# A change to a kernel

A Trainium2 kernel in raw Bass. Each change is traced through the code before it is run; then its result is given, and at the end why.

## The inputs

The reference program's inputs, by name, type and shape:

~~~text
x: float32 [100000, 64]
src: int32 [25000]
dst: int32 [25000]
edge_attr_32: float32 [25000, 32]
edge_weight: float32 [25000]
L0_gnn_W1: float32 [64, 128]
L0_gnn_b1: float32 [128]
L0_gnn_W2: float32 [128, 64]
L0_gnn_b2: float32 [64]
L1_gnn_W1: float32 [64, 128]
L1_gnn_b1: float32 [128]
L1_gnn_W2: float32 [128, 64]
L1_gnn_b2: float32 [64]
L2_gnn_W: float32 [64, 64]
L2_gnn_attn_l: float32 [64]
L2_gnn_attn_r: float32 [64]
L2_gnn_bias: float32 [64]
L3_gnn_mW1: float32 [160, 128]
L3_gnn_mb1: float32 [128]
L3_gnn_mW2: float32 [128, 64]
L3_gnn_mb2: float32 [64]
L3_gnn_uW1: float32 [128, 128]
L3_gnn_ub1: float32 [128]
L3_gnn_uW2: float32 [128, 64]
L3_gnn_ub2: float32 [64]
~~~

## The kernel

This version passes the check below. Parts that the changes do not touch are left out, as marked.

~~~python
from contextlib import ExitStack
import concourse.bass as bass
from concourse import mybir
F32 = mybir.dt.float32
I32 = mybir.dt.int32
ALU = mybir.AluOpType
ACT = mybir.ActivationFunctionType
AX_X = mybir.AxisListType.X
N = 100000
E = 25000
D = 64
DE = 32
H = 128
R = 125
# ... lines 15 to 17 left out
TC = 4
CH = R * TC
CW = TC * D
NT = E // R
NC = E // CH
# ... lines 23 to 29 left out
        self.sem, self.base = sem, base
# ... lines 31 to 33 left out
def at_least(eng, sem, value):
    if isinstance(value, int) and value <= 0:
        return
    if isinstance(sem, Shared):
        sem, value = sem.sem, value + sem.base
    eng.wait_ge(sem, value)
def build(nc, t, out):
    ctx = ExitStack()
    with ctx:
        def sb(name, shape, dt=F32):
            return ctx.enter_context(nc.sbuf_tensor(name, shape, dt))
        def sem(name):
            return ctx.enter_context(nc.semaphore(name))
# ... lines 47 to 53 left out
        t1_d = dram("t1_x1", (2 * E, D))
        t2_d = dram("t2_h2", (2 * E, D))
        t3_d = dram("t3_x2", (2 * E, D))
        t4_d = dram("t4_x3", (2 * E, D))
# ... lines 58 to 60 left out
        z_d = dram("z_cols", (NC, D + 2, CH))
        decay_d = dram("decay_row", (NC, CH))
        ex_d = dram("ex_row", (NC, CH))
        x3f_d = dram("x3_filled", (NC, D, CH))
# ... lines 65 to 69 left out
        w_top = [sb(f"w_top{s}", [128, H]) for s in range(3)]
        w_bot = [sb(f"w_bot{s}", [128, H]) for s in range(3)]
        w_dn = [sb(f"w_dn{s}", [H, 128]) for s in range(3)]
        b_up = sb("b_up", [H, 3])
        b_dn = sb("b_dn", [128, 3])
        b_row = sb("b_row", [128, 4, D])
# ... lines 76 to 93 left out
        d0_t = sb("d0_t", [R, NT])
        d1_t = sb("d1_t", [R, NT])
# ... lines 96 to 129 left out
        h2_r_all = [sb(f"h2_r{i}", [128, BW]) for i in range(2)]
        h2_r = [b[0:R, :] for b in h2_r_all]
# ... lines 132 to 137 stand in the diff
        sq_b = sb("sq_b", [R, BW])
        ss = [sb(f"ss{i}", [R, TB]) for i in range(2)]
# ... lines 140 to 148 left out
        l_a = [sb(f"l_a{i}", [R, TC * 128]) for i in range(4)]
        l_b = [sb(f"l_b{i}", [R, CW]) for i in range(4)]
# ... lines 151 to 154 left out
        l_up = [b[:, 0:CH] for b in x3_r_all + x4_r_all]
        l_ea = [b[:, 0:CH] for b in h0_r_all + h2_r_all]
# ... lines 157 to 168 stand in the diff
        zero1 = sb("zero1", [128, 1])
        bank = [ctx.enter_context(nc.psum_tensor(f"bank{i}", [128, 512], F32)) for i in range(4)]
        pair = [ctx.enter_context(nc.psum_tensor(f"pair{i}", [128, 2, 512], F32)) for i in range(2)]
# ... lines 172 to 184 left out
        Cn = sems("chain", "rowsT xT up hid dn res resT h0 h0b h2 h2b sq ssum std rstd"
# ... lines 186 to 210 left out
        edge_loads = [(dst_c[:, 1:CH + 1], dst2), (dst_c[1:NC, 0:1], dst2[0:NC - 1, CH - 1:CH]),
                      (dst_c[0:NC - 1, CH + 1:CH + 2], dst2[1:NC, 0:1]),
                      (ew_c[:, :], t["edge_weight"].rearrange("(c j) -> c j", j=CH)),
# ... lines 214 to 220 stand in the diff
        MS = (LAST + 5) // 2
        UNITS = 6 * MS
        W0 = NB // 2
        def unit(m, u):
            q, pos = u // 3, u % 3
            real = (not isinstance(m, int)) or 0 <= 6 * m + u < UNITS
# ... lines 227 to 244 left out
        def half(buf):
            return buf[:, :].rearrange("p (k f) -> p k f", f=128)[:, :, 0:D]
        def n_view(ap):
            return ap.rearrange("p (j f) -> p j f", f=D)
        def spread(col, n):
            return col.unsqueeze(2).to_broadcast([R, n, D])
        def row_bias(i, n):
            return b_row[0:R, i, :].unsqueeze(1).to_broadcast([R, n, D])
        def chunk_slots(slot, eng):
            for k in range(8):
                slot(k, k % 4, k // 4, True, k > 0)
            with eng.Fori(2, NC // 4, 1) as j:
                for q in range(4):
                    slot(j * 4 + q, q, j, True, True)
# ... lines 259 to 264 stand in the diff
        def level_sems(names, twice=()):
            made = {}
            for name in names.split():
                if name not in shared:
                    shared[name], counted[name] = sem(f"level_{name}"), 0
                made[name] = Shared(shared[name], counted[name])
                counted[name] += NC * (2 if name in twice else 1)
            return made
        def in_turn(name, n, per_chunk):
            made = []
            for r in range(n):
                key = f"{name}{r}"
                if key not in shared:
                    shared[key], counted[key] = sem(f"level_{key}"), 0
# ... lines 279 to 285 stand in the diff
        LE = level_sems("msg agg aggT den den2 rden t1 t2 t3 sq ssum std rstd rows", twice=("msg",))
        LF = level_sems("msg msgT fill")
        LG = level_sems("srcT scol up hid dn msg agg up2 hid2 dn2 t1 t2 sq ssum std rstd rows")
        LD["c"], LD["ct"], LD["ca"] = sem("score_steps"), sem("score_transposes"), sem("score_exp")
        A_ld, A_st = in_turn("ld", 4, 48), in_turn("st", 4, 16)
        B_ld, B_ga, B_st = in_turn("ld", 4, 32), in_turn("ga", 4, 64), in_turn("st", 4, 16)
        C_ld, C_ga, C_st = in_turn("ld", 4, 48), in_turn("ga", 4, 64), in_turn("st", 4, 16)
        D_ld, D_ga, D_st = in_turn("ld", 4, 16), in_turn("ga", 4, 64), in_turn("zst", 2, 16)
        G_ld, G_st = in_turn("ld", 4, 64), in_turn("st", 4, 16)
        F_ld, F_st = in_turn("ld", 4, 32), in_turn("zst", 2, 16)
        M_ld, M_ga, M_sc = in_turn("ld", 4, 80), in_turn("ga", 4, 64), in_turn("sc", 2, 64)
        s_ones = sem("gat_ones_row")
        def all_stored(eng, st, k_total=NC, n=4):
# ... lines 299 to 301 left out
        def _(sp):
# ... lines 303 to 373 left out
            sp.wait_ge(s_ones, N_ONES)
            sp.wait_ge(s_rows, 32)
            for r in range(2):
                sp.wait_ge([P["xds0"], P["xds1"]][r], 16 * len(range(r, NI, 2)))
# ... lines 378 to 384 stand in the diff
                        for s in used:
                            at_least(sp, s, k - 3)
                    for to, frm in pairs:
                        sp.dma_start(to, frm).then_inc(ld[q].sem, 16)
                def st_chunk(k, q):
                    to, frm = where(k, q)
                    at_least(sp, done, k + 1)
# ... lines 392 to 408 stand in the diff
            def v4(ap):
# ... lines 410 to 426 stand in the diff
            sp.dma_start(s1_c[:, 1, :], z_d[:, D + 1, :]).then_inc(s_rows, 16)
            sp.wait_ge(LD["c"], D_ROWS)
            sp.dma_start(decay_d, s2_c[:, 0, :]).then_inc(s_rows, 16)
            sp.dma_start(ex_d, s2_c[:, 1, :]).then_inc(s_rows, 16)
            sp.wait_ge(s_rows, 96)
# ... lines 432 to 445 stand in the diff
                if not first:
                    at_least(sp, LG["rows"], k - 3)
                for to, frm in [(l_in[q][D:128, :], x3f_d[k]), (l_up[q][D:128, :], x3f_d[k]),
                                (l_ea[q][0:DE, :], t["edge_attr_cols"].rearrange("f (c j) -> c f j", j=CH)[k]),
                                (l_k[q][0:D, :], bc(keep_d, k, D)), (v4(l_b[q][:, :]), rows_of(t4_d)[k])]:
# ... lines 451 to 620 left out
        def _(pe):
            T = nc.tensor
# ... lines 623 to 634 left out
            for a, what in enumerate(order):
                for k in range(TC):
                    mm = turn(bank[a % 4][0:R, k * NC:(k + 1) * NC], what[:, k * R:(k + 1) * R], NC, R)
# ... lines 638 to 644 left out
            def slot(m, u):
                a = unit(m, u + 1)
                if a.real:
                    if a.stage == 0 and not (isinstance(a.i, int) and a.i >= LAST):
                        pe.wait_ge([Cn["in0"], Cn["in1"]][a.par], (m + (u + 1) // 3 // 2) * 16 + 16
                                   if not isinstance(m, int) else 16 * (a.i // 2 + 1))
                    if a.stage == 1:
                        at_least(pe, Cn["rows"], a.n - 4 if not isinstance(a.n, int) or a.i >= 2 else 0)
                    if a.stage == 2:
                        at_least(pe, Cn["rows2"], a.i - 1)
                    at_least(pe, Cn["xT"], a.n)
                    for k in range(4):
                        mm = turn(bank[0][:, k * R:(k + 1) * R], rows_in[a.stage][a.par][:, 128 * k:128 * k + 128], R, 128)
                    mm.then_inc(Cn["rowsT"], 1)
                a = unit(m, u)
                if a.real:
                    pe.wait_ge(Cn["xT"], a.n + 1)
                    at_least(pe, Cn["hid"], a.n - 1)
                    T.matmul(pair[a.b2][:, 0, 0:CH], w_top[a.stage][:, :], xT[a.b3][:, :], start=True, stop=True)
                    T.matmul(pair[a.b2][:, 1, 0:CH], w_bot[a.stage][:, :], xT[a.b3][:, :], start=True, stop=True)\
                     .then_inc(Cn["up"], 1)
                a = unit(m, u - 2)
                if a.real:
                    pe.wait_ge(Cn["res"], a.n + 1)
                    at_least(pe, Cn["rows"], a.n - 1)
                    for k in range(4):
                        to, columns = bank[2 + a.b2][0:R, 128 * k:128 * k + 128], rT[a.b2][:, k * R:(k + 1) * R]
                        if a.stage == 0:
                            mm = T.matmul(to, columns, cmat[:, :], start=True, stop=True)
                        else:
                            mm = turn(to, columns, 128, R)
                    mm.then_inc(Cn["resT"], 1)
                a = unit(m, u - 1)
                if a.real:
                    pe.wait_ge(Cn["hid"], a.n + 1)
                    at_least(pe, Cn["res"], a.n)
                    T.matmul(bank[1][0:D, 0:CH], w_dn[a.stage][:, 0:D], hid[a.b2][:, 0, :], start=True, stop=True)
                    T.matmul(bank[1][D:128, 0:CH], w_dn[a.stage][:, 0:D], hid[a.b2][:, 1, :], start=True, stop=True)\
                     .then_inc(Cn["dn"], 1)
# ... lines 684 to 690 stand in the diff
                return mm
            def cols_to_tiles(dst, src):
                for k in range(TC):
                    mm = turn(dst[0:R, k * 128:(k + 1) * 128], src[:, k * R:(k + 1) * R], 128, R)
                return mm
            def down_rows(dst, h, w):
                for k in range(TC):
                    mm = T.matmul(dst[0:R, 128 * k:128 * k + 128], h[:, k * R:(k + 1) * R], w[:, :], start=True, stop=True)
# ... lines 699 to 748 stand in the diff
                if front:
                    at_least(pe, LC["msg"], k + 1)
                    at_least(pe, LC["agg"], k)
                    tiles_to_cols(MT, m_r[p]).then_inc(LC["msgT"].sem, 1)
                    at_least(pe, LC["agg"], k + 1)
                    at_least(pe, LC["t2"], k)
                    cols_to_tiles(AT, agg[p]).then_inc(LC["aggT"].sem, 1)
            chunk_slots(slot_c, pe)
            at_least(pe, LC["rows"], NC)
            def slot_d(k, q, h, front, back):
                p = q % 2
                if front:
# ... lines 761 to 763 left out
                    tiles_to_cols(MT, m_r[p]).then_inc(LD["lkyT"].sem, 1)
                if back:
                    kb, qb, hb, pb = before(k, q, h)
                    at_least(pe, LD["col"], kb + 1)
                    at_least(pe, LD["zc"], kb)
                    T.matmul(HT[0:128, 0:CH], gat_w[:, :], lxT[pb][:, :], start=True, stop=True).then_inc(LD["zx"].sem, 1)
            chunk_slots(slot_d, pe)
            summaries(1, LD["c"], D_SUM1, LD["ct"])
            pe.wait_ge(LD["c"], D_CARRY1)
            turn(bank[3][0:NC, 128:129], carry_r[0:1, 1:NC + 1], 1, NC).then_inc(LD["ct"], 1)
            summaries(1, LD["c"], D_SUM2, LD["ct"])
            pe.wait_ge(LD["c"], D_CARRY2)
# ... lines 776 to 782 left out
                    cols_to_tiles(AT, agg[p]).then_inc(LE["aggT"].sem, 1)
# ... lines 784 to 790 left out
                    tiles_to_cols(MT, m_r[p]).then_inc(LF["msgT"].sem, 1)
            chunk_slots(slot_f, pe)
            at_least(pe, LF["fill"], NC)
            def slot_m(k, q, h, front, back):
# ... lines 795 to 799 left out
                if back:
                    kb, qb, hb, pb = before(k, q, h)
# ... lines 802 to 809 left out
                    T.matmul(HT[:, 0:CH], w_edge[:, :], l_ea[q][:, :], start=False, stop=True).then_inc(LG["up"].sem, 1)
# ... lines 811 to 817 left out
                    T.matmul(XT[0:D, 0:CH], w_msg2[:, :], lhid[p][:, :], start=True, stop=True).then_inc(LG["dn"].sem, 1)
            chunk_slots(slot_m, pe)
        @block.scalar
        def _(act):
            A = nc.scalar
# ... lines 823 to 827 left out
            def root(dst, src):
                return A.activation(dst, src, ACT.Sqrt, bias=eps[0:R, :], scale=1.0 / D)
            def slot(m, u):
                a = unit(m, u + 1)
                if a.real:
                    act.wait_ge(Cn["rowsT"], a.n + 1)
                    at_least(act, Cn["res"], a.n - 2)
                    A.activation(xT[a.b3][:, :], bank[0][:, 0:CH], ACT.Copy).then_inc(Cn["xT"], 1)
                a = unit(m, u - 5)
                if a.real and a.stage == 1:
                    act.wait_ge(Cn["ssum2"], a.i + 1)
                    at_least(act, Cn["rstd2"], a.i)
                    root(sd_b[:, :], ss_b[:, :]).then_inc(Cn["std2"], 1)
                a = unit(m, u - 3)
                if a.real:
                    at_least(act, Cn["rstd"], a.n - 1)
                    act.wait_ge(Cn["ssum"], a.n + 1)
                    root(sd[a.b2][:, :], ss[a.b2][:, :]).then_inc(Cn["std"], 1)
                a = unit(m, u)
                if a.real:
                    act.wait_ge(Cn["up"], a.n + 1)
                    at_least(act, Cn["dn"], a.n - 1)
                    A.activation(hid[a.b2][:, :, :], pair[a.b2][:, :, 0:CH], ACT.Relu,
                                 bias=b_up[:, a.stage:a.stage + 1]).then_inc(Cn["hid"], 1)
                a = unit(m, u - 2)
                if a.real:
                    at_least(act, Cn["ssum"], a.n - 1)
                    act.wait_ge(Cn["resT"], a.n + 1)
                    A.activation(sq[a.b2][:, :], bank[2 + a.b2][0:R, :], ACT.Square).then_inc(Cn["sq"], 1)
                a = unit(m, u - 3)
                if a.real and a.stage == 1:
                    act.wait_ge(Cn["y"], a.i + 1)
                    at_least(act, Cn["ssum2"], a.i)
                    A.activation(sq_b[:, :], y_r[:, :], ACT.Square).then_inc(Cn["sq2"], 1)
            node_slots(slot, act, [(1, MS - 1)], [MS - 1])
# ... lines 863 to 904 stand in the diff
            chunk_slots(slot_c, act)
            def slot_d(k, q, h, front, back):
                p = q % 2
                if front:
                    at_least(act, LD["lkyT"], k + 1)
                    at_least(act, LD["zx"], k - 1)
                    A.activation(lxT[p][:, :], MT[:, 0:CH], ACT.Copy).then_inc(LD["col"].sem, 1)
                if back:
                    kb, qb, hb, pb = before(k, q, h)
# ... lines 914 to 918 left out
                    A.activation(zx[pb][:, :], HT[0:D + 2, 0:CH], ACT.Copy).then_inc(LD["zc"].sem, 1)
            at_least(act, LC["rows"], NC)
            chunk_slots(slot_d, act)
            act.wait_ge(LD["c"], D_EXP)
            A.activation(s2_c[:, :, :], s3_c[:, :, :], ACT.Exp).then_inc(LD["ca"], 1)
# ... lines 924 to 927 left out
            def slot_m(k, q, h, front, back):
# ... lines 929 to 933 left out
                if back:
                    kb, qb, hb, pb = before(k, q, h)
# ... lines 936 to 941 left out
                    A.activation(lhid[p][:, :], HT[:, 0:CH], ACT.Relu, bias=b_msg[:, :]).then_inc(LG["hid"].sem, 1)
                    at_least(act, LG["dn"], k + 1)
                    at_least(act, LG["agg"], k - 3)
                    A.activation(l_m[q][0:D, :], XT[0:D, 0:CH], ACT.Identity, bias=b_msg2[:, :]).then_inc(LG["msg"].sem, 1)
# ... lines 946 to 951 left out
        def _(dve):
# ... lines 953 to 958 left out
            def prep(ins):
                c[1] += 1
                ins.then_inc(s_prep, 1)
                dve.wait_ge(s_prep, c[1])
# ... lines 963 to 1016 left out
            V.tensor_copy(in_tiles(d0_t[:, :]), tiled(0)).then_inc(s_c, 1)
            V.tensor_copy(in_tiles(d1_t[:, :]), tiled(1)).then_inc(s_c, 1)
# ... lines 1019 to 1024 left out
            V.tensor_copy(info_r[:, :, 1], d0_t[:, :]).then_inc(s_c, 1)
            V.tensor_copy(info_r[:, :, 2], d1_t[:, :]).then_inc(s_c, 1)
# ... lines 1027 to 1029 left out
            def centre(view, n, width, m):
                prep(V.tensor_reduce(m, view, AX_X, ALU.add))
                prep(V.tensor_scalar(m, m, -1.0 / width, None, ALU.mult))
                prep(V.tensor_tensor(view, view, m.unsqueeze(2).to_broadcast([128, n, width]), ALU.add))
            centre(b_row[:, :, :], 4, D, mean6[:, 0:4])
            for s in range(3):
                centre(w_dn[s][:, 0:D].unsqueeze(1), 1, D, mean6[:, 4 + s:5 + s])
            prep(V.memset(cmat[:, :], 0.0))
            for half_of in (slice(0, D), slice(D, 128)):
# ... lines 1039 to 1044 stand in the diff
            centre(gat_raw[:, :].unsqueeze(1), 1, D, mean6[:, 7:8])
            prep(V.tensor_copy(gat_w[0:D, 0:D], gat_raw[0:D, :]))
            for s, i in enumerate((0, 1, 3)):
                prep(V.tensor_copy(b_two[:, s, 0:D], b_row[:, i, :]))
                prep(V.tensor_copy(b_two[:, s, D:128], b_row[:, i, :]))
            assert c[1] == PREP_TWO
# ... lines 1051 to 1061 left out
            def slot_of(mode):
                def slot(m, u):
# ... lines 1064 to 1074 left out
                        V.tensor_reduce(ss[a.b2][:, :], n_view(sq[a.b2][:, :]), AX_X, ALU.add).then_inc(Cn["ssum"], 1)
# ... lines 1076 to 1170 left out
            step(V.tensor_tensor(w0_t[:, :], w0_t[:, :], gfl[:, :], ALU.mult))
            step(V.tensor_tensor(gidx[:, :], w0_t[:, :], gbase[:, :], ALU.add))
# ... lines 1173 to 1180 stand in the diff
            for buf in l_ea + l_a + g_row + m_r + u_r + agg:
                V.memset(buf[:, :], 0.0).then_inc(s_ones, 1)
            dve.wait_ge(s_ones, N_ONES)
            def v4(ap):
                return ap.rearrange("p (k f) -> p k f", f=D)
            def tile_scalar(tt, k):
                return tt[:, bass.ds(k * TC, TC)].unsqueeze(2).to_broadcast([R, TC, D])
            def finish(S, kb, qb, hb, val, st):
                at_least(dve, S["sq"], kb + 1)
                V.tensor_reduce(lss[:, :], v4(lsq[:, :]), AX_X, ALU.add).then_inc(S["ssum"].sem, 1)
                at_least(dve, S["std"], kb + 1)
                V.reciprocal(lrs[:, :], lsd[:, :]).then_inc(S["rstd"].sem, 1)
                at_least(dve, S["rstd"], kb + 1)
                if st is not None:
                    at_least(dve, st[qb], hb * 16)
                V.tensor_tensor(v4(n_r[qb][:, :]), v4(val), spread(lrs[:, :], TC), ALU.mult).then_inc(S["rows"].sem, 1)
            def scan(S, k, q, data, width, name_done, first, msg_sem):
                at_least(dve, msg_sem, k + 1)
                init = 0.0 if first else agg[(q - 1) % 2][0:width, CH - 1:CH]
                V.tensor_tensor_scan(agg[q % 2][0:width, :], l_k[q][0:width, :], data, init,
                                     ALU.mult, ALU.add).then_inc(name_done.sem, 1)
# ... lines 1202 to 1260 stand in the diff
                p = q % 2
                if front:
                    at_least(dve, C_ga[q], h * 64 + 64)
                    at_least(dve, LC["msgT"], k - 1)
                    V.tensor_tensor(half(m_r[p]), half(g_row[q]), tile_scalar(w1_t, k), ALU.mult)\
                     .then_inc(LC["msg"].sem, 1)
                    at_least(dve, C_ld[q], h * 48 + 48)
                if back:
                    kb, qb, hb, pb = before(k, q, h)
                    V.tensor_tensor(v4(v_r[:, :]), half(l_a[qb]), tile_scalar(d1_t, kb), ALU.mult).then_inc(LC["t1"].sem, 1)
# ... lines 1271 to 1273 left out
                    V.tensor_tensor(v4(w_r[:, :]), v4(v_r[:, :]), ATv, ALU.add).then_inc(LC["t2"].sem, 1)
                    at_least(dve, LC["t2"], kb + 1)
                    V.tensor_tensor(v4(v_r[:, :]), v4(w_r[:, :]), tile_scalar(d1_t, kb), ALU.mult).then_inc(LC["t3"].sem, 1)
                    at_least(dve, LC["t3"], kb + 1)
                    V.tensor_tensor(w_r[:, :], v_r[:, :], l_b[qb][:, :], ALU.add).then_inc(LC["t4"].sem, 1)
                    at_least(dve, LC["t4"], kb + 1)
                    V.tensor_tensor(v4(w_r[:, :]), v4(w_r[:, :]), row_bias(1, TC), ALU.add).then_inc(LC["t5"].sem, 1)
# ... lines 1281 to 1297 left out
                                           ALU.mult, ALU.max).then_inc(LD["lky2"].sem, 1)
# ... lines 1299 to 1345 left out
            def slot_g(k, q, h, front, back):
                if front:
                    at_least(dve, G_ld[q], h * 64 + 64)
                    V.tensor_tensor(l_z[q][0:D, :], l_z[q][0:D, :], l_m[q][0:D, :], ALU.mult).then_inc(LE["msg"].sem, 1)
                    V.tensor_copy(l_z[q][D:D + 1, :], l_m[q][D:D + 1, :]).then_inc(LE["msg"].sem, 1)
# ... lines 1351 to 1355 left out
                                         ALU.mult, ALU.add).then_inc(LE["agg"].sem, 1)
                if back:
                    kb, qb, hb, pb = before(k, q, h)
# ... lines 1359 to 1365 left out
                    V.tensor_tensor(v4(v_r[:, :]), AT65[:, :, 0:D], spread(lden[:, :], TC), ALU.mult).then_inc(LE["t1"].sem, 1)
                    at_least(dve, LE["t1"], kb + 1)
                    at_least(dve, LE["rows"], kb)
                    V.tensor_tensor(w_r[:, :], v_r[:, :], l_b[qb][:, :], ALU.add).then_inc(LE["t2"].sem, 1)
                    at_least(dve, LE["t2"], kb + 1)
                    V.tensor_tensor(v4(w_r[:, :]), v4(w_r[:, :]), row_bias(2, TC), ALU.add).then_inc(LE["t3"].sem, 1)
# ... lines 1372 to 1381 left out
                     .then_inc(LF["msg"].sem, 1)
# ... lines 1383 to 1394 left out
            def slot_m(k, q, h, front, back):
                p = q % 2
                if back:
                    kb, qb, hb, pb = before(k, q, h)
                    at_least(dve, LG["dn2"], kb + 1)
                    V.tensor_tensor(v4(v_r[:, :]), OTv, v4(l_b[qb][:, :]), ALU.add).then_inc(LG["t1"].sem, 1)
                    at_least(dve, LG["t1"], kb + 1)
                    at_least(dve, LG["rows"], kb)
                    V.tensor_tensor(v4(w_r[:, :]), v4(v_r[:, :]), row_bias(3, TC), ALU.add).then_inc(LG["t2"].sem, 1)
                if front:
# ... lines 1405 to 1407 left out
                    V.tensor_tensor_scan(l_up[q][0:D, :], l_k[q][0:D, :], l_m[q][0:D, :], init,
                                         ALU.mult, ALU.add).then_inc(LG["agg"].sem, 1)
                if back:
# ... lines 1411 to 1414 left out
                    finish(LG, kb, qb, hb, w_r[:, :], None)
            chunk_slots(slot_m, dve)
# ... lines 1417 to 1419 left out
C_DD = 18
# ... lines 1421 to 1428 stand in the diff
        "L2_gnn_W", "L2_gnn_attn_l", "L2_gnn_attn_r", "L2_gnn_bias", "L3_gnn_mW1", "L3_gnn_mb1", "L3_gnn_mW2",
        "L3_gnn_mb2", "L3_gnn_uW1", "L3_gnn_ub1", "L3_gnn_uW2", "L3_gnn_ub2"]
# ... lines 1431 to 1449 left out
~~~

## The check

Each version is built for the chip and then run in the instruction-level simulator with its race detector on. The run must end, and the outputs must be finite and agree with the reference within bounds. A version can fail by a data race, a semaphore race, a deadlock, NaN or inf, wrong values, a read of memory that it has not written, or a refusal by the build. The simulator fills memory that was never written with NaN and refuses most reads of bytes that still belong to an earlier tile. The race detector takes semaphore waits and drains, with what follows from them, as order. Queue order serves between TensorE's matmuls and transposes, except in the row-tile case below; on another engine it does not order a compute instruction's write after an earlier compute instruction's read, whatever the distance. It also counts as data races, when nothing orders them, two engines on one PSUM bank and 32-partition quadrant, reads included; two matmuls from different row tiles of one tiling mode into one bank and quadrant; and two Pool instructions in which different Q7 cores both read or both write the same 16 partitions, the cores being counted from each operand's start partition. A wait on an engine's compute instruction covers its earlier compute instructions. Most reads of SBUF or PSUM bytes last written under another tensor's name are refused, padding included.

## Change 1, to the kernel above

~~~diff
--- before.py
+++ after.py
@@ -132,6 +132,7 @@
         xT = [sb(f"xT{i}", [128, CH]) for i in range(3)]
         hid = [sb(f"hid{i}", [128, 2, CH]) for i in range(2)]
         rT = [sb(f"rT{i}", [128, CH]) for i in range(2)]
+        x_up = sb("x_up", [128, 128])
         cmat = sb("cmat", [128, 128])
         sq = [sb(f"sq{i}", [R, BW]) for i in range(2)]
         y_r = sb("y_r", [R, BW])
@@ -157,12 +158,13 @@
         m_r = [sb(f"m_r{i}", [R, TC * 128]) for i in range(2)]
         agg = [sb(f"agg{i}", [128, CH]) for i in range(2)]
         zx = [sb(f"zx{i}", [D + 2, CH]) for i in range(2)]
-        lxT = [sb(f"lxT{i}", [128, CH]) for i in range(2)]
+        lxT = [sb(f"lxT{i}", [128, CH]) for i in range(4)]
         lhid = [sb(f"lhid{i}", [128, CH]) for i in range(2)]
         lhid2 = [sb(f"lhid2{i}", [128, CH]) for i in range(2)]
         u_r = [sb(f"u_r{i}", [R, TC * 128]) for i in range(2)]
         v_r = sb("v_r", [R, CW])
-        w_r = sb("w_r", [R, CW])
+        w_rs = [sb(f"w_r{i}", [R, CW]) for i in range(2)]
+        w_r = w_rs[0]
         n_r = [sb(f"n_r{i}", [R, CW]) for i in range(4)]
         lsq = sb("lsq", [R, CW])
         lmn, lss, lsd, lrs, lden = (sb(f"l_{x}", [R, TC]) for x in ("mn", "ss", "sd", "rs", "den"))
@@ -214,7 +216,7 @@
                       (src_i[:, :], t["src_by_tile"]), (dst_i[:, :], t["dst_by_tile"]),
                       (ew_t[:, :], t["edge_weight_by_tile"])]
         ALL_E = 16 * len(edge_loads)
-        N_ONES = 3 + 4 + 4 + 4 + 2 + 2 + 2
+        N_ONES = 9 + 4 + 4 + 4 + 2 + 2 + 2
         N_SET = 13
         STAGE = [1, 0, 2]
         LAST = NB + NI
@@ -259,6 +261,20 @@
             for k in range(4 * (NC // 4), NC):
                 slot(k, k % 4, k // 4, True, True)
             slot(NC, NC % 4, NC // 4, False, True)
+        def lagged_slots(slot, eng, deepest):
+            def where(k, q, h):
+                def at(lag):
+                    if isinstance(k, int) and not 0 <= k - lag < NC:
+                        return None
+                    return k - lag, (q - lag) % 4, h + (q - lag) // 4, (q - lag) % 2
+                return at
+            for k in range(12):
+                slot(where(k, k % 4, k // 4))
+            with eng.Fori(3, NC // 4, 1) as j:
+                for q in range(4):
+                    slot(where(j * 4 + q, q, j))
+            for k in range(4 * (NC // 4), NC + deepest):
+                slot(where(k, k % 4, k // 4))
         def before(k, q, h):
             return k - 1, (q - 1) % 4, (h if q else h - 1), (q - 1) % 2
         shared, counted = {}, {}
@@ -279,7 +295,7 @@
                 made.append(Shared(shared[key], counted[key]))
                 counted[key] += per_chunk * len(range(r, NC, n))
             return made
-        LA = level_sems("msg msgT agg aggT xdT xcol up hid dn t1 t2 t3 t4 t5 msum mean cen sq ssum std rstd rows")
+        LA = level_sems("msg msgT agg aggT xdT xcol xc up hid dn t1 t2 t3 t4 sq ssum std rstd rows")
         LB = level_sems("msg msgT agg aggT t1 t2 u uT ucol up hid dn rows")
         LC = level_sems("msg msgT agg aggT t1 t2 t3 t4 t5 sq ssum std rstd rows")
         LD = level_sems("lky1 lky2 lkyT col zx zc")
@@ -378,7 +394,7 @@
                 sp.wait_ge(s0_sem[r], 32 * len(range(r, NI, 2)))
             def rows_of(table):
                 return chunks(table[0:E, :])
-            def level(loads, ld, used, st, done, where, width):
+            def level(loads, ld, used, st, done, where, behind=0):
                 def ld_chunk(k, q, first):
                     pairs = loads(k, q)
                     if not first:
@@ -392,17 +408,18 @@
                     sp.dma_start(to, frm).then_inc(st[q % len(st)].sem, 16)
                 for k in range(4):
                     ld_chunk(k, k, True)
-                for k in range(4):
-                    st_chunk(k, k)
-                    ld_chunk(k + 4, k, False)
-                with sp.Fori(1, NC // 4 - 1, 1) as j:
+                for k in range(8):
+                    ld_chunk(k + 4, k % 4, False)
+                    if k >= behind:
+                        st_chunk(k - behind, (k - behind) % 4)
+                with sp.Fori(2, NC // 4 - 1, 1) as j:
                     for q in range(4):
-                        st_chunk(j * 4 + q, q)
                         ld_chunk(j * 4 + (q + 4), q, False)
-                for k in range(4 * (NC // 4 - 1), NC):
-                    st_chunk(k, k % 4)
+                        st_chunk(j * 4 + (q - behind), (q - behind) % 4)
+                for k in range(4 * (NC // 4 - 1), NC + behind):
                     if k + 4 < NC:
                         ld_chunk(k + 4, k % 4, False)
+                    st_chunk(k - behind, (k - behind) % 4)
             def bc(row_d, k, p):
                 return row_d[k].rearrange("(a f) -> a f", a=1).to_broadcast([p, CH]) if isinstance(k, int) \
                     else row_d[k].rearrange("(a f) -> a f", a=1).to_broadcast([p, CH])
@@ -410,17 +427,17 @@
                 return ap.rearrange("p (k f) -> p k f", f=D)
             level(lambda k, q: [(v4(l_src[q][:, :]), chunks(t0_d)[k]), (half(l_a[q]), chunks(xd_d)[k]),
                                 (l_k[q][0:D, :], bc(keep_d, k, D))],
-                  A_ld, [LA["rows"]], A_st, LA["rows"], lambda k, q: (rows_of(t1_d)[k], v4(n_r[q][:, :])), CW)
+                  A_ld, [LA["xdT"], LA["agg"]], A_st, LA["rows"], lambda k, q: (rows_of(t1_d)[k], v4(n_r[q][:, :])), behind=3)
             all_stored(sp, A_st)
             level(lambda k, q: [(half(l_a[q]), rows_of(t1_d)[k]), (l_k[q][0:D, :], bc(keep_d, k, D))],
-                  B_ld, [LB["rows"]], B_st, LB["rows"], lambda k, q: (rows_of(t2_d)[k], v4(n_r[q][:, :])), CW)
+                  B_ld, [LB["agg"], LB["t1"]], B_st, LB["rows"], lambda k, q: (rows_of(t2_d)[k], v4(n_r[q][:, :])), behind=3)
             all_stored(sp, B_st)
             level(lambda k, q: [(half(l_a[q]), rows_of(t2_d)[k]), (v4(l_b[q][:, :]), rows_of(t1_d)[k]),
                                 (l_k[q][0:D, :], bc(keep_d, k, D))],
-                  C_ld, [LC["rows"]], C_st, LC["rows"], lambda k, q: (rows_of(t3_d)[k], v4(n_r[q][:, :])), CW)
+                  C_ld, [LC["rows"]], C_st, LC["rows"], lambda k, q: (rows_of(t3_d)[k], v4(n_r[q][:, :])))
             all_stored(sp, C_st)
             level(lambda k, q: [(half(l_a[q]), rows_of(t3_d)[k])],
-                  D_ld, [LD["lky2"]], D_st, LD["zc"], lambda k, q: (z_d[k], zx[q % 2][:, :]), CW)
+                  D_ld, [LD["lky2"]], D_st, LD["zc"], lambda k, q: (z_d[k], zx[q % 2][:, :]))
             for r in range(2):
                 at_least(sp, D_st[r], 16 * len(range(r, NC, 2)))
             sp.dma_start(s1_c[:, 0, :], z_d[:, D, :]).then_inc(s_rows, 16)
@@ -432,14 +449,14 @@
             sp.wait_ge(s_ones, N_ONES)
             level(lambda k, q: [(l_z[q][0:D, :], z_d[k, 0:D, :]), (l_m[q][:, :], bc(ex_d, k, D + 1)),
                                 (l_k[q][:, :], bc(decay_d, k, D + 1)), (v4(l_b[q][:, :]), rows_of(t3_d)[k])],
-                  G_ld, [LE["rows"]], G_st, LE["rows"], lambda k, q: (rows_of(t4_d)[k], v4(n_r[q][:, :])), CW)
+                  G_ld, [LE["rows"]], G_st, LE["rows"], lambda k, q: (rows_of(t4_d)[k], v4(n_r[q][:, :])))
             all_stored(sp, G_st)
             def mirror(eng, k):
                 return (NC - 1) - k if isinstance(k, int) else eng.snap(k * -1 + (NC - 1))
             level(lambda k, q: [(half(l_a[q]), rows_of(t4_d)[mirror(sp, k)]),
                                 (l_k[q][0:D, :], bc(on_d, mirror(sp, k), D))],
                   F_ld, [LF["fill"]], F_st, LF["fill"],
-                  lambda k, q: (x3f_d[mirror(sp, k)], agg[q % 2][0:D, :]), CW)
+                  lambda k, q: (x3f_d[mirror(sp, k)], agg[q % 2][0:D, :]))
             for r in range(2):
                 at_least(sp, F_st[r], 16 * len(range(r, NC, 2)))
             def ld_m(k, q, first):
@@ -684,7 +701,7 @@
             node_slots(slot, pe, [(1, LAST // 2)], range(LAST // 2, MS))
             MT, XT, HT, OT, AT, UT = bank[0], bank[1], pair[0][:, 0, :], bank[2], bank[3], pair[0][:, 1, :]
             HT2 = pair[1][:, 0, :]
-            MS_ = pair[1][:, 1, :]
+            XC = pair[1][:, 1, :]
             def tiles_to_cols(dst, src):
                 for k in range(TC):
                     mm = turn(dst[:, k * R:(k + 1) * R], src[:, k * 128:(k + 1) * 128], R, 128)
@@ -699,50 +716,62 @@
                 return mm
             pe.wait_ge(Cn["rows"], UNITS)
             pe.wait_ge(s_ones, N_ONES)
-            def slot_a(k, q, h, front, back):
-                p = q % 2
-                if front:
+            def slot_a(at):
+                if c := at(0):
+                    k, q, h, p = c
                     at_least(pe, A_ld[q], h * 48 + 48)
                     at_least(pe, LA["xcol"], k)
                     tiles_to_cols(XT, l_a[q]).then_inc(LA["xdT"].sem, 1)
+                if c := at(1):
+                    k, q, h, p = c
                     at_least(pe, LA["msg"], k + 1)
                     at_least(pe, LA["agg"], k)
                     tiles_to_cols(MT, m_r[p]).then_inc(LA["msgT"].sem, 1)
-                if back:
-                    kb, qb, hb, pb = before(k, q, h)
-                    at_least(pe, LA["agg"], kb + 1)
-                    at_least(pe, LA["t2"], kb)
-                    cols_to_tiles(AT, agg[pb]).then_inc(LA["aggT"].sem, 1)
-                if front:
                     at_least(pe, LA["xcol"], k + 1)
                     at_least(pe, LA["hid"], k)
-                    T.matmul(HT[:, 0:CH], w_top[0][:, :], lxT[p][:, :], start=True, stop=True).then_inc(LA["up"].sem, 1)
-                if back:
-                    at_least(pe, LA["hid"], kb + 1)
-                    at_least(pe, LA["t1"], kb)
-                    down_rows(OT, lhid[pb], w_dn[0]).then_inc(LA["dn"].sem, 1)
-            chunk_slots(slot_a, pe)
+                    T.matmul(HT[:, 0:CH], w_top[0][:, :], lxT[q][:, :], start=True, stop=True).then_inc(LA["up"].sem, 1)
+                if c := at(2):
+                    k, q, h, p = c
+                    at_least(pe, LA["agg"], k + 1)
+                    at_least(pe, LA["t2"], k)
+                    for i in range(TC):
+                        mm = T.matmul(AT[0:R, i * 128:(i + 1) * 128], agg[p][:, i * R:(i + 1) * R], cmat[:, :],
+                                      start=True, stop=True)
+                    mm.then_inc(LA["aggT"].sem, 1)
+                    at_least(pe, LA["hid"], k + 1)
+                    at_least(pe, LA["t1"], k)
+                    down_rows(OT, lhid[p], w_dn[0]).then_inc(LA["dn"].sem, 1)
+                    at_least(pe, LA["t4"], k)
+                    down_rows(XC, lxT[q], x_up).then_inc(LA["xc"].sem, 1)
+            lagged_slots(slot_a, pe, 5)
             at_least(pe, LA["rows"], NC)
-            def slot_b(k, q, h, front, back):
-                p = q % 2
-                if front:
+            def slot_b(at):
+                if c := at(3):
+                    k, q, h, p = c
+                    at_least(pe, LB["u"], k + 1)
+                    at_least(pe, LB["ucol"], k)
+                    tiles_to_cols(UT, u_r[p]).then_inc(LB["uT"].sem, 1)
+                if c := at(1):
+                    k, q, h, p = c
                     at_least(pe, LB["msg"], k + 1)
                     at_least(pe, LB["agg"], k)
                     tiles_to_cols(MT, m_r[p]).then_inc(LB["msgT"].sem, 1)
+                if c := at(2):
+                    k, q, h, p = c
                     at_least(pe, LB["agg"], k + 1)
                     at_least(pe, LB["t2"], k)
                     cols_to_tiles(AT, agg[p]).then_inc(LB["aggT"].sem, 1)
-                if back:
-                    kb, qb, hb, pb = before(k, q, h)
-                    at_least(pe, LB["u"], kb + 1)
-                    at_least(pe, LB["ucol"], kb)
-                    tiles_to_cols(UT, u_r[pb]).then_inc(LB["uT"].sem, 1)
-                    at_least(pe, LB["ucol"], kb + 1)
-                    T.matmul(HT[:, 0:CH], w_top[1][:, :], lxT[pb][:, :], start=True, stop=True).then_inc(LB["up"].sem, 1)
-                    at_least(pe, LB["hid"], kb + 1)
-                    at_least(pe, LB["rows"], kb)
-                    down_rows(OT, lhid[pb], w_dn[1]).then_inc(LB["dn"].sem, 1)
-            chunk_slots(slot_b, pe)
+                if c := at(4):
+                    k, q, h, p = c
+                    at_least(pe, LB["hid"], k + 1)
+                    at_least(pe, LB["rows"], k)
+                    down_rows(OT, lhid[p], w_dn[1]).then_inc(LB["dn"].sem, 1)
+                if c := at(3):
+                    k, q, h, p = c
+                    at_least(pe, LB["ucol"], k + 1)
+                    at_least(pe, LB["hid"], k)
+                    T.matmul(HT[:, 0:CH], w_top[1][:, :], lxT[p][:, :], start=True, stop=True).then_inc(LB["up"].sem, 1)
+            lagged_slots(slot_b, pe, 5)
             at_least(pe, LB["rows"], NC)
             def slot_c(k, q, h, front, back):
                 p = q % 2
@@ -863,42 +892,56 @@
             MT, XT, HT, OT, AT, UT = bank[0], bank[1], pair[0][:, 0, :], bank[2], bank[3], pair[0][:, 1, :]
             HT2 = pair[1][:, 0, :]
             def norm(S, kb):
-                at_least(act, S["cen"] if S is LA else S["t5"] if S is LC else S["t3"] if S is LE else S["t2"], kb + 1)
+                at_least(act, S["t5"] if S is LC else S["t3"] if S is LE else S["t2"], kb + 1)
                 at_least(act, S["ssum"], kb)
-                A.activation(lsq[:, :], w_r[:, :] if S is not LA else v_r[:, :], ACT.Square).then_inc(S["sq"].sem, 1)
+                A.activation(lsq[:, :], w_r[:, :], ACT.Square).then_inc(S["sq"].sem, 1)
                 at_least(act, S["ssum"], kb + 1)
                 at_least(act, S["rstd"], kb)
                 root(lsd[:, :], lss[:, :]).then_inc(S["std"].sem, 1)
-            def slot_a(k, q, h, front, back):
-                p = q % 2
-                if front:
-                    at_least(act, LA["xdT"], k + 1)
-                    at_least(act, LA["up"], k - 1)
-                    A.activation(lxT[p][0:D, :], XT[0:D, 0:CH], ACT.Copy).then_inc(LA["xcol"].sem, 1)
+            def slot_a(at):
+                if c := at(1):
+                    k, q, h, p = c
                     at_least(act, LA["up"], k + 1)
                     at_least(act, LA["dn"], k - 1)
                     A.activation(lhid[p][:, :], HT[:, 0:CH], ACT.Relu, bias=b_up[:, 0:1]).then_inc(LA["hid"].sem, 1)
-                if back:
-                    norm(LA, before(k, q, h)[0])
+                if c := at(4):
+                    k, q, h, p = c
+                    at_least(act, LA["ssum"], k + 1)
+                    at_least(act, LA["rstd"], k)
+                    root(lsd[:, :], lss[:, :]).then_inc(LA["std"].sem, 1)
+                if c := at(0):
+                    k, q, h, p = c
+                    at_least(act, LA["xdT"], k + 1)
+                    at_least(act, LA["xc"], k - 3)
+                    A.activation(lxT[q][0:D, :], XT[0:D, 0:CH], ACT.Copy).then_inc(LA["xcol"].sem, 1)
+                if c := at(3):
+                    k, q, h, p = c
+                    at_least(act, LA["t4"], k + 1)
+                    at_least(act, LA["ssum"], k)
+                    A.activation(lsq[:, :], w_rs[p][:, :], ACT.Square).then_inc(LA["sq"].sem, 1)
             act.wait_ge(s_ones, N_ONES)
-            chunk_slots(slot_a, act)
-            def slot_b(k, q, h, front, back):
-                if back:
-                    kb, qb, hb, pb = before(k, q, h)
-                    at_least(act, LB["uT"], kb + 1)
-                    at_least(act, LB["up"], kb - 1)
-                    A.activation(lxT[pb][0:D, :], UT[0:D, 0:CH], ACT.Copy).then_inc(LB["ucol"].sem, 1)
-                    at_least(act, LB["up"], kb + 1)
-                    at_least(act, LB["dn"], kb - 1)
-                    A.activation(lhid[pb][:, :], HT[:, 0:CH], ACT.Relu, bias=b_up[:, 1:2]).then_inc(LB["hid"].sem, 1)
-                    at_least(act, LB["dn"], kb + 1)
-                    at_least(act, B_st[qb], hb * 16)
-                    A.activation(n_r[qb][:, :].rearrange("p (k f) -> p k f", f=D),
+            lagged_slots(slot_a, act, 5)
+            def slot_b(at):
+                if c := at(3):
+                    k, q, h, p = c
+                    at_least(act, LB["uT"], k + 1)
+                    at_least(act, LB["up"], k - 1)
+                    A.activation(lxT[p][0:D, :], UT[0:D, 0:CH], ACT.Copy).then_inc(LB["ucol"].sem, 1)
+                if c := at(4):
+                    k, q, h, p = c
+                    at_least(act, LB["dn"], k + 1)
+                    at_least(act, B_st[q], h * 16)
+                    A.activation(n_r[q][:, :].rearrange("p (k f) -> p k f", f=D),
                                  OT[0:R, :].rearrange("p (k f) -> p k f", f=128)[:, :, 0:D], ACT.Copy)\
                      .then_inc(LB["rows"].sem, 1)
+                if c := at(3):
+                    k, q, h, p = c
+                    at_least(act, LB["up"], k + 1)
+                    at_least(act, LB["dn"], k - 1)
+                    A.activation(lhid[p][:, :], HT[:, 0:CH], ACT.Relu, bias=b_up[:, 1:2]).then_inc(LB["hid"].sem, 1)
             at_least(act, LA["rows"], NC)
             all_stored(act, A_st)
-            chunk_slots(slot_b, act)
+            lagged_slots(slot_b, act, 5)
             def slot_c(k, q, h, front, back):
                 if back:
                     norm(LC, before(k, q, h)[0])
@@ -1039,6 +1082,9 @@
                 prep(V.memset(cmat[half_of, half_of], -1.0 / D))
             dve.wait_ge(s_pool0, 2)
             prep(V.tensor_tensor(cmat[:, :], cmat[:, :], ident[:, :], ALU.add))
+            prep(V.memset(x_up[:, :], 0.0))
+            prep(V.tensor_copy(x_up[0:D, 0:D], cmat[0:D, 0:D]))
+            prep(V.tensor_copy(x_up[D:D + 1, 0:D], b_row[D:D + 1, 0, :]))
             prep(V.tensor_tensor(gat_tmp[:, :], gat_raw[:, :], gat_att[:, :], ALU.mult))
             prep(V.tensor_reduce(gat_w[0:D, D:D + 1], gat_tmp[0:D, :], AX_X, ALU.add))
             prep(V.tensor_reduce(gat_w[D:128, D + 1:D + 2], gat_tmp[D:128, :], AX_X, ALU.add))
@@ -1173,8 +1219,10 @@
             step(V.tensor_copy(w0_t[:, :], info_r[:, :, 1]))
             step(V.tensor_tensor(w1_t[:, :], info_r[:, :, 2], ew_t[:, :], ALU.mult))
             assert c[0] == C_ALL
-            for i in range(2):
+            for i in range(4):
                 V.memset(lxT[i][:, :], 0.0).then_inc(s_ones, 1)
+                dve.wait_ge(s_ones, 2 + i * 2)
+                V.memset(lxT[i][D:D + 1, :], 1.0).then_inc(s_ones, 1)
             for r in range(2):
                 dve.wait_ge(iso_sem0[r], 32 * len(range(r, NI, 2)))
                 dve.wait_ge(iso_sem1[r], 48 * len(range(r, NI, 2)))
@@ -1202,59 +1250,79 @@
             MT, XT, OT, AT = bank[0], bank[1], bank[2], bank[3]
             OTv = OT[0:R, :].rearrange("p (k f) -> p k f", f=128)[:, :, 0:D]
             ATv = AT[0:R, :].rearrange("p (k f) -> p k f", f=128)[:, :, 0:D]
-            def slot_a(k, q, h, front, back):
-                p = q % 2
-                if front:
+            XCv = pair[1][0:R, 1, :].rearrange("p (k f) -> p k f", f=128)[:, :, 0:D]
+            def slot_a(at):
+                if c := at(1):
+                    k, q, h, p = c
+                    at_least(dve, LA["aggT"], k - 1)
+                    scan(LA, k, q, MT[0:D, 0:CH], D, LA["agg"], isinstance(k, int) and k == 0, LA["msgT"])
+                if c := at(3):
+                    k, q, h, p = c
+                    at_least(dve, LA["t4"], k)
+                    at_least(dve, LA["dn"], k + 1)
+                    V.tensor_tensor(v4(v_r[:, :]), OTv, tile_scalar(d0_t, k), ALU.mult).then_inc(LA["t1"].sem, 1)
+                if c := at(4):
+                    k, q, h, p = c
+                    at_least(dve, LA["sq"], k + 1)
+                    V.tensor_reduce(lss[:, :], v4(lsq[:, :]), AX_X, ALU.add).then_inc(LA["ssum"].sem, 1)
+                if c := at(3):
+                    k, q, h, p = c
+                    at_least(dve, LA["t1"], k + 1)
+                    at_least(dve, LA["aggT"], k + 1)
+                    V.tensor_tensor(v4(v_r[:, :]), v4(v_r[:, :]), ATv, ALU.add).then_inc(LA["t2"].sem, 1)
+                if c := at(0):
+                    k, q, h, p = c
                     at_least(dve, A_ld[q], h * 48 + 48)
                     at_least(dve, LA["msgT"], k - 1)
                     V.tensor_tensor(half(m_r[p]), v4(l_src[q][:, :]), tile_scalar(w0_t, k), ALU.mult)\
                      .then_inc(LA["msg"].sem, 1)
-                if back:
-                    kb, qb, hb, pb = before(k, q, h)
-                    at_least(dve, LA["dn"], kb + 1)
-                    at_least(dve, LA["rows"], kb)
-                    V.tensor_tensor(v4(v_r[:, :]), OTv, tile_scalar(d0_t, kb), ALU.mult).then_inc(LA["t1"].sem, 1)
-                    at_least(dve, LA["t1"], kb + 1)
-                    at_least(dve, LA["aggT"], kb + 1)
-                    V.tensor_tensor(v4(w_r[:, :]), v4(v_r[:, :]), ATv, ALU.add).then_inc(LA["t2"].sem, 1)
-                    at_least(dve, LA["t2"], kb + 1)
-                    V.tensor_tensor(v4(v_r[:, :]), v4(w_r[:, :]), tile_scalar(d0_t, kb), ALU.mult).then_inc(LA["t3"].sem, 1)
-                    at_least(dve, LA["t3"], kb + 1)
-                    V.tensor_tensor(v4(w_r[:, :]), v4(v_r[:, :]), half(l_a[qb]), ALU.add).then_inc(LA["t4"].sem, 1)
-                    at_least(dve, LA["t4"], kb + 1)
-                    V.tensor_tensor(v4(w_r[:, :]), v4(w_r[:, :]), row_bias(0, TC), ALU.add).then_inc(LA["t5"].sem, 1)
-                    at_least(dve, LA["t5"], kb + 1)
-                    V.tensor_reduce(lmn[:, :], v4(w_r[:, :]), AX_X, ALU.add).then_inc(LA["msum"].sem, 1)
-                    at_least(dve, LA["msum"], kb + 1)
-                    V.tensor_scalar(lmn[:, :], lmn[:, :], -1.0 / D, None, ALU.mult).then_inc(LA["mean"].sem, 1)
-                    at_least(dve, LA["mean"], kb + 1)
-                    V.tensor_tensor(v4(v_r[:, :]), v4(w_r[:, :]), spread(lmn[:, :], TC), ALU.add).then_inc(LA["cen"].sem, 1)
-                if front:
-                    at_least(dve, LA["aggT"], k - 1)
-                    scan(LA, k, q, MT[0:D, 0:CH], D, LA["agg"], isinstance(k, int) and k == 0, LA["msgT"])
-                if back:
-                    finish(LA, kb, qb, hb, v_r[:, :], A_st)
-            chunk_slots(slot_a, dve)
-            def slot_b(k, q, h, front, back):
-                p = q % 2
-                if front:
+                if c := at(3):
+                    k, q, h, p = c
+                    at_least(dve, LA["t2"], k + 1)
+                    V.tensor_tensor(v4(v_r[:, :]), v4(v_r[:, :]), tile_scalar(d0_t, k), ALU.mult).then_inc(LA["t3"].sem, 1)
+                if c := at(4):
+                    k, q, h, p = c
+                    at_least(dve, LA["std"], k + 1)
+                    V.reciprocal(lrs[:, :], lsd[:, :]).then_inc(LA["rstd"].sem, 1)
+                if c := at(3):
+                    k, q, h, p = c
+                    at_least(dve, LA["t3"], k + 1)
+                    at_least(dve, LA["xc"], k + 1)
+                    at_least(dve, LA["rows"], k - 1)
+                    V.tensor_tensor(v4(w_rs[p][:, :]), v4(v_r[:, :]), XCv, ALU.add).then_inc(LA["t4"].sem, 1)
+                if c := at(4):
+                    k, q, h, p = c
+                    at_least(dve, LA["rstd"], k + 1)
+                    at_least(dve, A_st[q], h * 16)
+                    V.tensor_tensor(v4(n_r[q][:, :]), v4(w_rs[p][:, :]), spread(lrs[:, :], TC), ALU.mult)\
+                     .then_inc(LA["rows"].sem, 1)
+            lagged_slots(slot_a, dve, 5)
+            def slot_b(at):
+                if c := at(1):
+                    k, q, h, p = c
+                    at_least(dve, B_ld[q], h * 32 + 32)
+                    at_least(dve, LB["aggT"], k - 1)
+                    scan(LB, k, q, MT[0:D, 0:CH], D, LB["agg"], isinstance(k, int) and k == 0, LB["msgT"])
+                if c := at(2):
+                    k, q, h, p = c
+                    at_least(dve, LB["u"], k)
+                    V.tensor_tensor(v4(v_r[:, :]), half(l_a[q]), tile_scalar(d1_t, k), ALU.mult).then_inc(LB["t1"].sem, 1)
+                    at_least(dve, LB["t1"], k + 1)
+                    at_least(dve, LB["aggT"], k + 1)
+                    V.tensor_tensor(v4(v_r[:, :]), v4(v_r[:, :]), ATv, ALU.add).then_inc(LB["t2"].sem, 1)
+                if c := at(0):
+                    k, q, h, p = c
                     at_least(dve, B_ga[q], h * 64 + 64)
                     at_least(dve, LB["msgT"], k - 1)
                     V.tensor_tensor(half(m_r[p]), half(g_row[q]), tile_scalar(w1_t, k), ALU.mult)\
                      .then_inc(LB["msg"].sem, 1)
-                    at_least(dve, B_ld[q], h * 32 + 32)
-                    at_least(dve, LB["aggT"], k - 1)
-                    scan(LB, k, q, MT[0:D, 0:CH], D, LB["agg"], isinstance(k, int) and k == 0, LB["msgT"])
-                    at_least(dve, LB["u"], k)
-                    V.tensor_tensor(v4(v_r[:, :]), half(l_a[q]), tile_scalar(d1_t, k), ALU.mult).then_inc(LB["t1"].sem, 1)
-                    at_least(dve, LB["t1"], k + 1)
-                    at_least(dve, LB["aggT"], k + 1)
-                    V.tensor_tensor(v4(w_r[:, :]), v4(v_r[:, :]), ATv, ALU.add).then_inc(LB["t2"].sem, 1)
+                if c := at(2):
+                    k, q, h, p = c
                     at_least(dve, LB["t2"], k + 1)
                     at_least(dve, LB["uT"], k - 1)
-                    V.tensor_tensor(half(u_r[p]), v4(w_r[:, :]), tile_scalar(d1_t, k), ALU.mult).then_inc(LB["u"].sem, 1)
+                    V.tensor_tensor(half(u_r[p]), v4(v_r[:, :]), tile_scalar(d1_t, k), ALU.mult).then_inc(LB["u"].sem, 1)
             at_least(dve, LA["rows"], NC)
-            chunk_slots(slot_b, dve)
+            lagged_slots(slot_b, dve, 5)
             at_least(dve, LB["rows"], NC)
             all_stored(dve, B_st)
             def slot_c(k, q, h, front, back):
@@ -1421,8 +1489,8 @@
 C_DINV = 23
 C_INFO = 31
 C_ALL = 37
-PREP_TWO = 29
-PREP_ALL = 36
+PREP_TWO = 32
+PREP_ALL = 39
 D_SUM1, D_CARRY1, D_SUM2, D_CARRY2, D_EXP, D_ROWS = 4, 7, 15, 18, 24, 25
 _INS = ["x", "dst", "edge_weight",
         "L0_gnn_W1", "L0_gnn_b1", "L0_gnn_W2", "L0_gnn_b2", "L1_gnn_W1", "L1_gnn_b1", "L1_gnn_W2", "L1_gnn_b2",
~~~

### Trace

**Step 1. Hunks in order.**
- SBUF: adds `x_up` (512 B per partition), takes `lxT` from 2 to 4 buffers (+4000 B), `w_r` becomes `w_rs[0..1]` (+1024 B).
- `N_ONES` leading term goes from 3 to 9.
- New `lagged_slots`.
- `LA` drops t5, msum, mean, cen and gains xc.
- `level` loads before it stores and takes `behind`; A and B use 3 and new `used` lists.
- PE: `slot_a` and `slot_b` are lagged; XC is `pair[1][:,1,:]`; aggT in `slot_a` becomes a matmul with `cmat`.
- ACT: `norm` loses its LA case; `slot_a` and `slot_b` are lagged.
- DVE: three more `prep` calls, ones rows in `lxT`, new `slot_a` and `slot_b`.
- `PREP_TWO` 32, `PREP_ALL` 39.

**Step 2. Space and counts.** Growth is about 5.5 KB per partition. The total cannot be formed because many allocations are left out. Three `prep` lines sit before `assert c[1] == PREP_TWO`, so 29 becomes 32 and 36 becomes 39. For `s_ones`, the old 3 was two `lxT` memsets plus one unseen increment. Now it is 8 plus 1. The waits `2 + i * 2` ask for 2, 4, 6, 8. With the unseen increment, the first zero memset makes 2, its ones row 3, the next zero memset 4. Only both together reach 2, so no other increment can stand in. The unseen increment is not between this loop and `dve.wait_ge(s_ones, N_ONES)`, since those lines are all printed. Its place is left out.

**Step 3. Loop coverage.** NC = 50. `lagged_slots` covers k = 0..11, then 12..47 (j = 3..11), then 48..54. Lag 4 reaches 50 at k = 54 and returns None; chunk 49 at lag 4 is slot 53. In the Fori the lowest chunk is 12 - 4 = 8, so nothing is out of range. For k = 12, q = 0, lag 1: q becomes 3, h = 3 - 1 = 2, chunk 11. Correct.
`level`, behind 3: loads 0..3, then 4..11, Fori j = 2..10 loads 12..47, tail loads 48 and 49. Stores are 0..4, then 5..40, then 41..49. With behind 0: 0..7, 8..43, 44..49. Each is once.

**Step 4. Is the algebra of level A the same?** Old: d0·(d0·OT + agg) + x + bias, then mean removed. New: `w_dn` columns and `b_row` are centred already, agg goes through `cmat` (I - 1/D per 64-block), x through `x_up` with the same block, and row D of `x_up` times the ones row of `lxT` adds the bias. Scaling by d0 is per node and commutes with centring over features. `t4` therefore arrives centred.

**Step 5. Does the ones row leak into other matmuls?** `up` contracts `w_top[0][:, :]` with `lxT` over 128 partitions, so row 64 of `w_top` matters. In the node phase the same `w_top` meets `xT`, whose rows 64..127 hold another node's data that `w_bot` handles. Those `w_top` rows must be zero for the starting version to pass, so 0 × 1 adds nothing, in A or B. Level D writes `lxT[p][:, :]` whole before `gat_w` reads it.

**Step 6. Level A buffers.**
- `lxT[q]`: xcol(k) waits xc ≥ k-3, so xc(k-4) is done, and up(k-4) before it on PE.
- `lhid[p]`: hid(k) waits dn ≥ k-1.
- `agg[p]`: scan waits aggT ≥ k-1. The carry read and the reuse of the other buffer are ordered because msgT(k) waited `agg` ≥ k.
- `v_r`: t1(k) waits t4 ≥ k; t2 and t3 each wait their predecessor, in place with identical patterns.
- `w_rs[p]`: t4(k) waits rows ≥ k-1. rows(k-2) followed rstd, std, ssum and sq(k-2), so the ACT read is covered too.
- `lsq`: sq(k) waits ssum ≥ k.

**Step 7. Are `lss` and `lrs` guarded, with no explicit wait on their last readers right before the overwrite?** ssum(k) waits only sq ≥ k+1. ACT slot k+3 issues std(k-1) (lag 4) before sq(k) (lag 3), and a wait on sq(k) covers it. rstd(k) overwrites `lrs`, read by rows(k-1) at the end of DVE slot k+3. It waits std(k), which waited ssum(k), issued in DVE slot k+4 after rows(k-1). Covered. `lsd`: std(k) waits rstd ≥ k.

**Step 8. PSUM in A.** XT: xdT waits xcol ≥ k. MT: msgT waits agg ≥ k. HT: hid ≥ k. AT: t2 ≥ k. OT: t1 ≥ k. XC: t4 ≥ k. Every reader waits its writer. The six views are six different banks. The Trainium skill's PSUM page asks for guarding by bank × quadrant; these waits do that. All matmuls there contract 128 rows or are 125-row transposes, so no second row tile enters. Each group is a single `start=True, stop=True` matmul, so clearing bits harms nothing. DVE t1, t2 and t4 each have one PSUM input, as the PSUM page requires.

**Step 9. Deadlock in A, slot s.** PE: xdT(s) needs xcol(s-1) (ACT slot s-1); msgT(s-1) needs msg(s-1) and agg(s-2) (DVE slot s-1); aggT(s-2) needs t2(s-3), in DVE slot s. That t2 needs scan(s-1), fed by msgT(s-1) already issued, and ssum(s-4), fed by sq(s-4) from ACT slot s-1. xc(s-2) needs t4(s-3), after rstd(s-4), which needs std(s-4). ACT reaches std after hid(s-1), which needs up(s-1), issued earlier in PE slot s. t4(s-3) needs xc(s-3), PE slot s-1. No cycle.
SP: load k+4 waits xdT and agg of chunk k, then store k-3. DVE slot k, before agg(k), needs rows(k-4), whose buffer needs store k-8. Already issued.

**Step 10. Reloads.** In A, agg(k) covers the `l_k` read and, earlier on DVE, msg(k)'s `l_src` read; xdT(k) covers `l_a`, which DVE no longer reads. The `A_ld[q]` waits at h·48+48 by PE and DVE both precede reissue. In B, agg covers `l_k` and t1 covers `l_a`; t1 has no load wait, but scan(k) one slot earlier waited `B_ld[q]`.

**Step 11. Level B.** t1(k) waits u ≥ k, so `v_r` is free; u waits uT ≥ k-1 for `u_r[p]`; ucol waits up ≥ k-1; hid waits dn ≥ k-1; dn waits rows ≥ k for OT; up waits hid ≥ k for HT; uT waits ucol ≥ k for UT. Order in slot s: PE uT(s-3) uses u from DVE slot s-1, msgT(s-1) precedes aggT(s-2), and dn(s-4) uses hid and rows from ACT slot s-1. ACT ucol(s-3) needs uT and, from an earlier slot, up(s-5); rows(s-4) then needs dn(s-4), issued before up(s-3); hid last. No cycle. The Pool gather waits are left out.

**Step 12. Load-first in C, D, G, F.** Load k+4 waits the consumer of chunk k, which needs at most store k-1, issued already (`zx` and `agg` have two slots). No new cycle. Level boundaries: all engines wait LA and LB rows, and ACT waits `all_stored(act, A_st)` before writing `n_r`.

**Step 13. Weighing.** No fault followed. The riskiest new access is `ssum` overwriting `lss` without a wait on `std` right before it, closed by `at_least(dve, LA["sq"], k + 1)` with std ahead of sq on ACT. Residual risk lies in unseen SBUF total, unseen Pool waits and the unseen `s_ones` increment. The forecast is that it will pass.

Verdict before the run: it passes the check (chance of passing: 83 in 100).

### Result

The version passed the check.

## Why change 1 passed

A near version failed with a data race:

~~~text
RaceCondition: Single-core race (core 0)
WRITE(v_r) without proper synchronization with prior op READ(v_r) which is DVE instruction #2729, but this WRITE is only synchronized with DVE instructions through #2728.
Prior Instruction I-8898 : DVE TensorTensor wait:S[level_rows]>=46 out=[dt.float32@w_r1_set:[[256, 125], [1, 256]]] in=[dt.float32@v_r_set:[[256, 125], [1, 256]], dt.float32@pair1_set+512:[[1024, 125], [128, 4], [1, 64]]] op=AluOpType.add  update:S[level_t4]++1
[cut]
~~~

From that version to this one:

~~~diff
--- before.py
+++ after.py
@@ -1259,4 +1259,5 @@
                 if c := at(3):
                     k, q, h, p = c
+                    at_least(dve, LA["t4"], k)
                     at_least(dve, LA["dn"], k + 1)
                     V.tensor_tensor(v4(v_r[:, :]), OTv, tile_scalar(d0_t, k), ALU.mult).then_inc(LA["t1"].sem, 1)
@@ -1305,4 +1306,5 @@
                 if c := at(2):
                     k, q, h, p = c
+                    at_least(dve, LB["u"], k)
                     V.tensor_tensor(v4(v_r[:, :]), half(l_a[q]), tile_scalar(d1_t, k), ALU.mult).then_inc(LB["t1"].sem, 1)
                     at_least(dve, LB["t1"], k + 1)
~~~

The easiest break is `v_r`, now written and read in place across lagged chunks. In level A, t1(k) overwrites `v_r` while t4(k-1) may still read it; `at_least(dve, LA["t4"], k)` orders them. In level B, `at_least(dve, LB["u"], k)` orders t1(k) behind u(k-1). The near version lacks both lines.

Its message names the read: a TensorTensor from `v_r` and `pair1` into `w_r1`, waiting `level_rows`>=46 and incrementing `level_t4`. That is t4 of chunk 47, since `at_least(dve, LA["rows"], k - 1)` gives 46 and 47 is odd. The writer is cut; likely it is t1(48), in slot 51.

The place fits. In earlier slots the scan waits msgT, which PE issues after xc of the slot before, and xc waited t4. Slot 51 would scan chunk 50, and NC is 50, so that indirect order ends. t1(48) then has only its wait on dn(48), which PE issues before xc(48) waits t4(47). The explicit wait fills that gap. Level B has the same tail shape in slot 51 (not run separately).

The deciding rule is the check's own: on an engine other than TensorE, queue order does not order a compute instruction's write after an earlier compute instruction's read.

On a chip. No chip run of this version is shown, and a pass in the simulator leaves that open.

The trace in hindsight. The forecast was right. Step 6 decided it for level A ("t1(k) waits t4 ≥ k") and step 11 for level B ("t1(k) waits u ≥ k, so `v_r` is free"); the near version's failure shows the first is needed. Step 12 is false where it says "all engines wait LA and LB rows": ACT's printed code waits `LA["rows"]` but has no wait on `LB["rows"]`, which ACT itself increments. SP does wait both, through `at_least(sp, done, k + 1)` in `st_chunk`, and Pool's lines are left out. Step 13 ranked `lss` riskiest; the run shows `v_r` was a place that breaks. Step 5 inferred zero rows in `w_top` from left-out lines, and step 2 rested on an unseen `s_ones` increment; the pass settles both for the simulator, with the SBUF total and the Pool waits.

To carry over. When a pipelined rewrite updates one scratch buffer in place over lagged chunks, check its write-after-read wait in the drain slots too, where other stages' waits that gave an indirect order have dropped out.
